# A change to a kernel

A Trainium2 kernel in raw Bass. Each change is traced through the code before it is run; then its result is given, and at the end why.

## The inputs

From the reference program:

~~~python
kernel_name = 'mk_flamingo_gated_d2_seqx_r4_c77a97'
~~~

The reference program's inputs, by name, type and shape:

~~~text
x: float32 [8, 256, 1024]
ctx_4096: float32 [8, 256, 1024]
g_xattn: float32 [2]
g_ffn: float32 [2]
L0_xattn_wq: float32 [1024, 1024]
L0_xattn_wk: float32 [256, 1024]
L0_xattn_wv: float32 [256, 1024]
L0_xattn_wo: float32 [1024, 1024]
L0_xattn_ln_w: float32 [1024]
L0_ffn_W_base: float32 [1024, 1024]
L0_ffn_b_base: float32 [1024]
L0_ffn_enc0: float32 [32, 1024]
L0_ffn_enc1: float32 [8, 1024]
L0_ffn_coefs0: float32 [3, 1024, 32]
L0_ffn_coefs1: float32 [3, 1024, 8]
L0_ffn_mask0: bool [3, 1024, 32]
L0_ffn_mask1: bool [3, 1024, 8]
L1_xattn_Wq: float32 [256, 256]
L1_xattn_bq: float32 [256]
L1_xattn_Wk: float32 [256, 256]
L1_xattn_bk: float32 [256]
L1_xattn_Wv: float32 [256, 256]
L1_xattn_bv: float32 [256]
L1_xattn_proj_k: float32 [1024, 64]
L1_xattn_proj_v: float32 [1024, 64]
L1_xattn_Wm: float32 [256, 256]
L1_xattn_bm: float32 [256]
L1_ffn_weight: float32 [1024, 1024]
~~~

## The kernel

This version passes the check below. Parts that the changes do not touch are left out, as marked.

~~~python
from contextlib import ExitStack
import numpy as np
import concourse.bass as bass
from concourse import mybir
F32 = mybir.dt.float32
F32R = mybir.dt.float32r
BF16 = mybir.dt.bfloat16
U8 = mybir.dt.uint8
U32 = mybir.dt.uint32
ALU = mybir.AluOpType
ACT = mybir.ActivationFunctionType
AX_X = mybir.AxisListType.X
ABSMAX = bass.bass_isa.ReduceOp.absmax
P = 128
B, S, D = 8, 256, 1024
TT = S // P
# ... lines 17 to 23 left out
HD1, NH1, NK1 = 16, 16, 64
HT1 = P // HD1
CT1 = S // P
R0, R1, NE = 32, 8, 3
RR = R0 + R1
LN_EPS = 1e-5
FP8_MAX = 448.0
HALF_N = 512
# ... lines 32 to 43 left out
class Quant:
    def __init__(self, nc, es):
        def sb(name, shape, dt=F32):
            return es.enter_context(nc.sbuf_tensor("z_" + name, shape, dt))
# ... lines 48 to 52 left out
        self.row_max = sb("row_max", [P, B, TT])
        self.mean = sb("mean", [P, B, TT])
        self.rstd = sb("rstd", [P, B, TT])
# ... lines 56 to 60 left out
        self.sb = sb
    def scale_of(self, nc, dve, m, done):
        dve.wait_ge(self.all_done, done)
        at = 3 * (done - 1)
# ... lines 65 to 87 left out
def setup_stage(nc, ctx, g_xattn, g_ffn):
    sh = Shared()
    sh.ident = ctx.enter_context(nc.sbuf_tensor("ident", [P, P], F32))
    sh.gates = ctx.enter_context(nc.sbuf_tensor("gates", [P, 4], F32))
    sh.gate_raw = ctx.enter_context(nc.sbuf_tensor("gate_raw", [P, 4], F32))
    sh.minus_half = ctx.enter_context(nc.sbuf_tensor("minus_half", [P, 4], F32))
    sh.ident_done = ctx.enter_context(nc.semaphore("ident_done"))
    sh.held = ctx.enter_context(nc.semaphore("held"))
    sh.gates_loaded = ctx.enter_context(nc.semaphore("gates_loaded"))
# ... lines 97 to 113 left out
        self.hi, self.lo = self.both[:, 0], self.both[:, 1]
class Rows:
    def __init__(self, nc, es):
        self.batches = es.enter_context(nc.sbuf_tensor("rows", [P, 2, TT, D], F32))
# ... lines 118 to 122 left out
def context_stage(nc, sh, c, scratch, wq, first_x, first_norm):
    SLOTS, GROUP = 4, B // 2
# ... lines 125 to 132 left out
    with ExitStack() as es:
        sems = []
        es.callback(lambda: free_semaphores(nc, sems))
        def sb(name, shape, dt=F32):
            return es.enter_context(nc.sbuf_tensor("c_" + name, shape, dt))
        def sem(name):
            sems.append(nc.alloc_semaphore("c_" + name))
            return sems[-1]
        raw = sb("raw", [P, SLOTS, D])
# ... lines 142 to 180 left out
        block = es.enter_context(nc.Block())
# ... lines 182 to 238 left out
        def _(pe):
# ... lines 240 to 244 left out
            def key_parts(b):
# ... lines 246 to 248 left out
                for kt in range(KT):
                    if kt % QK == 0:
                        pe.wait_ge(raw_lo, ctx_chunk(b, kt // QK) + 1)
                    for half in range(HALF0):
                        cols = slice(half * P, (half + 1) * P)
# ... lines 254 to 257 left out
            def value_parts(b, t):
                u, rows = b % 2, slice(t * P, (t + 1) * P)
# ... lines 260 to 316 left out
        def _(dve):
# ... lines 318 to 320 left out
            def low_weight(n, part, hi, lo):
                kts = slice(QK * part, QK * (part + 1))
                low_of(n, lo[:, kts, 0:KV0], hi[:, kts, 0:KV0], raw[:, n % SLOTS, :].rearrange("p (k o) -> p k o", k=QK))
# ... lines 324 to 344 left out
            def finish_v1(b):
# ... lines 346 to 348 left out
                for odd in range(2):
                    lo, hi = odd * NK1, (odd + 1) * NK1
# ... lines 351 to 406 left out
        def _(act):
            def high_weight(n, part, hi):
                kts = slice(QK * part, QK * (part + 1))
                act.wait_ge(raw_loaded[n % SLOTS], 16 * (n // SLOTS + 1))
                nc.scalar.copy(hi[:, kts, 0:KV0], raw[:, n % SLOTS, :].rearrange("p (k o) -> p k o", k=QK)).then_inc(raw_hi, 1)
# ... lines 412 to 448 left out
class Norm:
    def __init__(self, nc, es, name, sh):
        def sb(n, shape):
            return es.enter_context(nc.sbuf_tensor(f"{name}_{n}", shape, F32))
        def sem(n):
            return es.enter_context(nc.semaphore(f"{name}_{n}"))
        self.nc, self.sh = nc, sh
        self.stats = sb("stats", [P, TT, 2, 6])
        self.moments = sb("moments", [P, TT, 2])
        self.tmp = sb("tmp", [P, 4, TT])
        self.rstd = sb("rstd", [P, TT])
        self.stats_done = sem("stats_done")
        self.moments_done = sem("moments_done")
        self.rstd_steps = sem("rstd_steps")
        self.normed = sem("normed")
# ... lines 464 to 480 left out
    STEPS, STEPS_RMS = 2, 6
# ... lines 482 to 510 left out
class StreamNorm(Norm):
    def __init__(self, nc, es, name, sh):
        super().__init__(nc, es, name, sh)
        self.mean = es.enter_context(nc.sbuf_tensor(f"{name}_mean", [P, B, TT], F32))
        self.var = es.enter_context(nc.sbuf_tensor(f"{name}_var", [P, B, TT], F32))
        self.rstds = es.enter_context(nc.sbuf_tensor(f"{name}_rstds", [P, B, TT], F32))
# ... lines 517 to 519 left out
    def keep(self, dve, b):
        nc, at = self.nc, bass.ds(b, 1)
# ... lines 522 to 525 left out
    def rstd_of_batch(self, pool, b):
        nc, rstd = self.nc, self.rstds[:, bass.ds(b, 1), :].rearrange("p b t -> p (b t)")
# ... lines 528 to 533 left out
    def normalise_tile(self, b, t, x, out):
        at = bass.ds(b, 1)
        self.nc.vector.tensor_scalar(out[:, t, :], x[:, t, :], self.mean[:, at, t], self.rstds[:, at, t],
                                     ALU.subtract, ALU.mult).then_inc(self.normed, 1)
def plain(tile):
    return tile.bitcast(F32)
def attn0_stage(nc, sh, c, scratch, wq, rows, norm):
# ... lines 541 to 557 left out
    with ExitStack() as es:
        def sb(name, shape, dt=F32):
            return es.enter_context(nc.sbuf_tensor("a_" + name, shape, dt))
        def sem(name):
            return es.enter_context(nc.semaphore("a_" + name))
        x = rows.batches[:, 0]
        at = -(-nc.sbuf_base // 32) * 32
# ... lines 565 to 570 left out
        q_hi = sb("q_hi", [P, KT, S], F32R)
        q_lo = sb("q_lo", [P, KT, S], F32R)
# ... lines 573 to 580 left out
        recip = sb("recip", [P, 2, TT, JH0, HD0])
# ... lines 582 to 613 left out
        o_ready = sem("o_ready")
# ... lines 615 to 619 left out
        block = es.enter_context(nc.Block())
# ... lines 621 to 718 left out
        def _(pool):
# ... lines 720 to 729 left out
            def split_xT(b, u, piece):
                at = kts_of(piece)
# ... lines 732 to 760 left out
        def _(pe):
# ... lines 762 to 768 left out
            def turned_wide(b):
                pe.wait_ge(wide_ready, 2 * b)
                for m in range(2):
                    for t in range(TT):
                        at = (m * TT + t) * P
# ... lines 774 to 882 left out
        def _(dve):
# ... lines 884 to 891 left out
            def split_first(f):
                at = kts_of(f)
# ... lines 894 to 903 left out
            def centre(b, u, piece):
                raw = xT_raw[:, u, kts_of(piece), :]
                nc.vector.tensor_tensor(raw, raw, per_token[:, 0:1, :].broadcast_to([P, 2, S]), ALU.subtract
                                        ).then_inc(xT_centred, 1)
            def scale(b, u, piece):
                raw = xT_raw[:, u, kts_of(piece), :]
# ... lines 910 to 912 left out
            def maximum(b, n):
                dve.wait_ge(scores_full, UNITS * b + n + 1)
                bank = 2 * (n % 2)
# ... lines 916 to 1039 left out
def mid_stage(nc, sh, c, scratch, quant, w_out, w_ffn, rows, stream, x2_norm, attn1_bias):
    ident = sh.ident
    STEPS, STACK = 2 * B, 3 * RR
    with ExitStack() as es:
        sems = []
        es.callback(lambda: free_semaphores(nc, sems))
        def sb(name, shape, dt=F32):
            return es.enter_context(nc.sbuf_tensor("m_" + name, shape, dt))
        def sem(name):
            sems.append(nc.alloc_semaphore("m_" + name))
            return sems[-1]
# ... lines 1051 to 1053 left out
        at = -(-nc.sbuf_base // 32) * 32
# ... lines 1055 to 1060 left out
        xn = x[:, 0]
# ... lines 1062 to 1082 left out
        block = es.enter_context(nc.Block())
# ... lines 1084 to 1163 left out
        def _(pool):
            nc.gpsimd.memset(x2_norm.eps[:, :], LN_EPS).then_inc(x2_norm.eps_filled, 1)
            pool.wait_ge(x2_norm.eps_filled, 1)
            for kt in range(KT):
                for h in range(2):
                    cols = slice(h * HALF_N, (h + 1) * HALF_N)
# ... lines 1170 to 1193 left out
        def _(pe):
            def products(s, t, h):
                u, w = s % 2, (w_out if s < B else w_ffn)
                rows_t, cols = slice(t * P, (t + 1) * P), slice(h * HALF_N, (h + 1) * HALF_N)
# ... lines 1198 to 1243 left out
        def _(dve):
            def low_of_o(s):
                src = rows.batches[:, 0].rearrange("p t (k s) -> p (t k) s", s=S) if s == 0 else plain(a_lo)[:, s % 2]
                for n in range(4):
                    cols = slice(2 * n, 2 * n + 2)
# ... lines 1249 to 1251 left out
            def low_of_x(f):
                s = B + f
                for n in range(4):
                    cols = slice(2 * n, 2 * n + 2)
                    dve.wait_ge(a_high, 4 * s + n + 1)
                    nc.vector.tensor_tensor(a_lo[:, s % 2, cols, :].rearrange("p k n -> p (k n)"), psT[:, n, :],
                                            plain(a_hi)[:, s % 2, cols, :].rearrange("p k n -> p (k n)"),
                                            ALU.subtract).then_inc(a_low, 1)
            def evict(s, t, h):
                cols = slice(h * HALF_N, (h + 1) * HALF_N)
# ... lines 1262 to 1268 left out
            def moments(f):
# ... lines 1270 to 1278 left out
            def largest_weight(kt):
                dve.wait_ge(weight_loaded[kt % 2], 16 * (kt // 2 + 1))
                nc.vector.tensor_reduce(quant.w_max[:, kt:kt + 1], x[:, 1, kt % 2, :], AX_X, ALU.max,
                                        apply_absolute_value=True).then_inc(wmax_done, 1)
            def full_tile(kt):
                dve.wait_ge(base_loaded[kt % 2], 16 * (kt // 2 + 1))
                for h in range(2):
                    cols = slice(h * HALF_N, (h + 1) * HALF_N)
# ... lines 1287 to 1303 left out
            nc.vector.tensor_tensor(enc_raw.bitcast(F32R), enc_raw, plain(enc_stack)[0:RR, :], ALU.subtract).then_inc(parts_lo, 1)
# ... lines 1305 to 1326 left out
            nc.vector.tensor_scalar(bias, bias, sh.gates[:, 2:3], None, ALU.mult).then_inc(bias_gated, 1)
            for f in range(B):
# ... lines 1329 to 1352 left out
                last.then_inc(x2_norm.stats_done, 1)
                x2_norm.aggregate(dve, f)
                x2_norm.keep(dve, f)
                if f < QUANTISED:
                    largest_weight(2 * f)
                    largest_weight(2 * f + 1)
                    if f == QUANTISED - 1:
                        dve.wait_ge(wmax_done, KT)
                        nc.vector.tensor_reduce(quant.part_max[:, 1:2], quant.w_max[:, :], AX_X, ALU.max).then_inc(quant.part_done, 1)
# ... lines 1362 to 1364 left out
        def _(act):
            def high_of_o(s):
# ... lines 1367 to 1369 left out
                else:
                    act.wait_ge(rows.o_loaded, 16)
                for n in range(4):
                    cols = slice(2 * n, 2 * n + 2)
                    nc.scalar.copy(a_hi[:, s % 2, cols, :], src[:, cols, :]).then_inc(a_high, 1)
# ... lines 1375 to 1381 left out
            def high_tile(kt):
                for h in range(2):
                    cols = slice(h * HALF_N, (h + 1) * HALF_N)
                    act.wait_ge(full_ready, 2 * kt + h + 1)
                    nc.scalar.copy(w_ffn.hi[:, kt, cols], rows.blocks[kt % 2][:, cols]).then_inc(tile_hi, 1)
            def spread_weight(kt):
                act.wait_ge(wraw_loaded[kt % 2], 16 * (kt // 2 + 1))
                nc.scalar.mul(w_scaled[kt % 2], w_total[kt % 2], quant.scale[:, 1:2])
                nc.scalar.mul(w_total[kt % 2], w_total[kt % 2], quant.w_shift[:, :]).then_inc(w_spread, 1)
            high_of_o(0)
            act.wait_ge(small_loaded, 32)
            nc.scalar.copy(enc_stack[0:RR, :], enc_raw).then_inc(parts_hi, 1)
            nc.scalar.copy(update_stack[0:RR, :], update_raw).then_inc(parts_hi, 1)
# ... lines 1395 to 1418 left out
def attn1_stage(nc, sh, c, scratch, quant, x, x2_norm, bias):
    ident = sh.ident
    PAIRS1, STACKED, TILES = NH1 // 2, 3 * 2 * HD1, 4
# ... lines 1422 to 1424 left out
    QDMAS = 16 * PARTS * PJ
    BANKS = 2
# ... lines 1427 to 1433 stand in the diff
        def sem(name):
# ... lines 1435 to 1449 stand in the diff
        krep = sb("krep", [P, PAIRS1, NK1])
        kT = sb("kT", [P, 2, PAIRS1, 2, NK1], F32R)
        v1 = sb("v1", [P, 2, PAIRS1, 2 * HD1])
        negmax = sb("negmax", [P, 2, 4, 2, CT1, PJ])
# ... lines 1454 to 1465 stand in the diff
        psO = es.enter_context(nc.psum_tensor("b_psO", [P, HALF_N], F32))
        psM = es.enter_context(nc.psum_tensor("b_psM", [P, HALF_N], F32))
        psB = es.enter_context(nc.psum_tensor("b_psB", [P, HALF_N], F32))
        norm3 = Norm(nc, es, "b_norm3", sh)
        wm_loaded, mask_loaded, consts_loaded = sem("wm_loaded"), sem("mask_loaded"), sem("consts_loaded")
# ... lines 1471 to 1475 left out
        query_full, q_ready, q_lo_ready = sem("query_full"), sem("q_ready"), sem("q_lo_ready")
# ... lines 1477 to 1479 left out
        shift_stacked = [sem(f"shift_stacked{h}") for h in range(2)]
        psP_full, exp_done = sem("psP_full"), sem("exp_done")
# ... lines 1482 to 1487 stand in the diff
        def real(b):
            return 0 <= b < B
        def query_bank(a, k):
            return psQ[:, :] if a or k == 0 else psO[:, :] if k == 3 else psP[:, k - 1, :]
        def output_bank(b, k):
            return psQ[:, :] if b < B - 1 or k == 0 else psO[:, :] if k == 3 else psP[:, k - 1, :]
        def spread_bank(b, h, t):
# ... lines 1495 to 1500 stand in the diff
                if b:
                    sp.wait_ge(kbd_ready, CT1 * b)
                sp.dma_start(keys[:, :, :], scratch["k1"][b].rearrange("p (t k) -> p t k", t=CT1)).then_inc(keys_loaded, 16)
# ... lines 1504 to 1515 left out
            def stack_query(a, h):
                if a:
                    sp.wait_ge(psP_full, PJ * (TILES * (a - 1) + 2 * h + 2))
                sp.wait_ge(q_lo_ready, TILES * a + 2 * h + 2)
                cols, slots = slice(h * HALF_N, (h + 1) * HALF_N), slice(2 * h, 2 * h + 2)
                pairs = plain(q_stack).rearrange("p (t j) n -> p j t n", t=CT1)
                for part, src in enumerate((q_hi, q_lo, q_hi)):
                    for j in range(PJ):
                        sp.dma_start(pairs[part * 2 * HD1:(part + 1) * 2 * HD1, j, :, cols],
                                     plain(src)[j * 2 * HD1:(j + 1) * 2 * HD1, slots, :]).then_inc(q_stacked[h], 16)
            def stack_shift(a, h):
# ... lines 1527 to 1529 left out
                for e in range(2):
                    sp.dma_start(plain(q_stack)[STACKED + e:STACKED + e + 1, :, h * HALF_N:(h + 1) * HALF_N],
                                 plain(shift)[e * PAIRS1:(e + 1) * PAIRS1, h, :]).then_inc(shift_stacked[h], 16)
            load_keys(0)
            sp.dma_start(mask[:], c["head_mask"]).then_inc(mask_loaded, 16)
# ... lines 1535 to 1542 stand in the diff
                    load_rows(b + 1)
                    load_v1(b + 1)
                if k == 1 and real(b + 2):
                    load_keys(b + 2)
                if k == 2 and real(b + 1):
                    stack_query(b + 1, 0)
                if k == 0 and real(b):
# ... lines 1550 to 1554 left out
        @block.gpsimd
        def _(pool):
# ... lines 1557 to 1559 left out
            def block_keys(b):
                pool.wait_ge(keys_loaded, 16 * (b + 1))
# ... lines 1562 to 1572 stand in the diff
                rows = x[:, b, t, h * HALF_N:(h + 1) * HALF_N]
                nc.gpsimd.tensor_tensor(rows, rows, y[:, n % 2, :], ALU.add).then_inc(added, 1)
            def low_reciprocals(b, h):
# ... lines 1576 to 1581 stand in the diff
                sb_, sh_ = (b - 1, 1) if k == 0 else (b, 0)
                if k % 2 == 0 and real(sb_):
                    low_reciprocals(sb_, sh_)
                if real(b + 1):
                    low_query(b + 1, k)
# ... lines 1587 to 1595 stand in the diff
            for k in range(TILES):
                add_output(outputs + k, B - 1, *tile_of(k))
                if k == 0:
                    norm3.rstd_of(pool, B - 2, rms=False)
# ... lines 1600 to 1617 stand in the diff
                t, h = tile_of(k)
                n = 4 * (TILES * a + k) + i
                if i == 0:
                    pe.wait_ge(q_ready, TILES * a + k + 1)
# ... lines 1622 to 1627 left out
            def turn_shift(a, h):
                pe.wait_ge(max_ready, 4 * (TILES * a + 2 * h + 2))
                spread_tiles = 4 * a + 2 * h - 3
                if spread_tiles > 0:
                    pe.wait_ge(o_ready, spread_tiles)
# ... lines 1633 to 1635 left out
            def turned_scores(b, k, j):
# ... lines 1637 to 1643 left out
                if n == 0:
                    pe.wait_ge(q_ready, TILES)
# ... lines 1646 to 1670 left out
            def spread_reciprocals(b, h, t):
                n = 2 * b + h
                if t == 0:
                    pe.wait_ge(recip_low, n + 1)
                    pe.wait_ge(shift_ready, min(n + 2, 2 * B))
                    if n:
                        pe.wait_ge(o_ready, 2 * n)
                elif n == 2 * B - 1:
                    pe.wait_ge(max_ready, 4 * TILES * B)
                else:
                    pe.wait_ge(shift_ready, min(n + 3, 2 * B))
                    pe.wait_ge(o_ready, 2 * n + 1)
                bank = spread_bank(b, h, t)
                for part in range(2):
                    nc.tensor.matmul(bank[:, part * S:(part + 1) * S], spread[:, t, part, :], recip_hi[:, :], start=True, stop=False)
                    last = nc.tensor.matmul(bank[:, part * S:(part + 1) * S], spread[:, t, part, :], recip_lo[:, :],
                                            start=False, stop=True)
                last.then_inc(psB_full, 1)
            def output(n, b, t, h, dt):
                if dt == 0:
                    if n == 0:
# ... lines 1692 to 1704 stand in the diff
                for dt in range(CT1):
                    query(0, k, dt)
# ... lines 1707 to 1717 left out
            outputs = 0
            for b, k in STEPS[TILES:]:
# ... lines 1720 to 1724 left out
                if (b, k) == (0, 0):
                    pe.wait_ge(consts_loaded, 48)
                    pe.wait_ge(spread_ready, 1)
                for half in range(2):
# ... lines 1729 to 1733 left out
                    if half == 0:
                        if k == 1 and real(b):
                            turn_shift(b, 1)
                        if k == 3 and real(b + 1):
                            turn_shift(b + 1, 0)
                        for dt in range(CT1):
                            if put:
                                output(outputs, ob, t, h, dt)
                        outputs += put
                if spreads and k % 2:
                    spread_reciprocals(sb_, sh_, 1)
# ... lines 1745 to 1750 stand in the diff
                    spread_reciprocals(sb_, sh_, 0)
            for k in range(2):
                for dt in range(CT1):
                    output(outputs + k, B - 1, *tile_of(k), dt)
            for t in range(CT1):
                spread_reciprocals(B - 1, 1, t)
            for k in range(2, TILES):
                for dt in range(CT1):
                    output(outputs + k, B - 1, *tile_of(k), dt)
        @block.vector
        def _(dve):
            nc.vector.tensor_scalar(bm[:, :], bm[:, :], sh.gates[:, 1:2], None, ALU.mult).then_inc(bm_gated, 1)
            def normalise_x2(b, h):
                cols, at = slice(h * HALF_N, (h + 1) * HALF_N), bass.ds(b, 1)
                if b:
                    dve.wait_ge(query_full, TILES * (b - 1) + 2 * h + 2)
# ... lines 1767 to 1772 stand in the diff
                if a and i == 0 and t == 0:
                    dve.wait_ge(shift_full, 2 * (a - 1) + h + 1)
                dve.wait_ge(scores_full, n + 1)
                nc.vector.tensor_reduce(negmax[:, h, i, :, t, :], psS[:, n % BANKS, :].rearrange("p (e j k) -> p e j k", e=2, j=PJ),
                                        AX_X, ALU.max, negate=True).then_inc(max_ready, 1)
            def low_keys(b):
                dve.wait_ge(kT_high, b + 1)
                lo, hi = 2 * 2 * HD1, STACKED
# ... lines 1781 to 1784 left out
            def reciprocals(b, h):
# ... lines 1786 to 1790 left out
                nc.vector.reciprocal(recip[:, :], psM[:, 0:S]).then_inc(recip_ready, 1)
            def normalise_o(b, h, t):
# ... lines 1793 to 1797 left out
                nc.vector.tensor_tensor(o[:, t, h * HALF_N:(h + 1) * HALF_N], spread_bank(b, h, t), o_raw[:, 2 * h + t, :], ALU.mult
                                        ).then_inc(o_ready, 1)
            def stats_x3(b, adds=None):
                dve.wait_ge(added, adds or TILES * (b + 1))
                hold(dve, sh)
                norm3.stats_of(x[:, b], 0)
            def moments_x3(b):
                norm3.moments_of(dve, b, x[:, b], last_tile_only=True)
            def keep_x3(b):
                dve.wait_ge(norm3.rstd_steps, norm3.STEPS * (b + 1))
# ... lines 1808 to 1820 stand in the diff
                sa, sk = scored_tile(b, k)
                sb_, sh_ = ((b - 1, 1), (b - 1, 1), (b, 0), (b, 0))[k]
                scored, spreads = real(sa), real(sb_)
# ... lines 1824 to 1826 left out
                if spreads and k % 2 == 0:
                    reciprocals(sb_, sh_)
# ... lines 1829 to 1837 stand in the diff
                if k == 0 and b >= 0 and real(b + 1):
                    normalise_x2(b + 1, 1)
                if k == 2 and real(b + 2):
                    normalise_x2(b + 2, 0)
                if spreads:
                    normalise_o(sb_, sh_, k % 2)
                if k == 1 and real(b - 2):
# ... lines 1845 to 1871 stand in the diff
                act.wait_ge(krep_loaded, 16 * PARTS * CT1 * (b + 1))
                if b >= 2:
# ... lines 1874 to 1877 left out
                last.then_inc(kT_high, 1)
            def copy_query(a, k):
# ... lines 1880 to 1891 stand in the diff
                act.wait_ge(shift_full, 2 * a + h + 1)
                if a:
                    act.wait_ge(shift_stacked[h], 32 * a)
                nc.scalar.copy(shift[:, h, :], psB[0:NH1, :]).then_inc(shift_ready, 1)
# ... lines 1896 to 1901 left out
            def high_reciprocals(b, h):
                act.wait_ge(recip_ready, 2 * b + h + 1)
                nc.scalar.copy(recip_hi[:, :], recip[:, :]).then_inc(recip_high, 1)
            def copy_output(n, b, t, h):
                act.wait_ge(out_full, n + 1)
                if n >= 2:
                    act.wait_ge(added, n - 1)
                nc.scalar.activation(y[:, n % 2, :], output_bank(b, 2 * h + t), ACT.Identity, bias=bm[:, t:t + 1], scale=sh.gates[:, 1:2]
                                     ).then_inc(y_ready, 1)
            def copy_o(b, k):
                n = TILES * b + k
                act.wait_ge(psO_full, n + 1)
# ... lines 1914 to 1919 stand in the diff
                copy_query(0, k)
            act.wait_ge(consts_loaded, 48)
            act.wait_ge(ones_ready, 1)
# ... lines 1923 to 1929 stand in the diff
                if real(b):
                    exponential(b, k, 0)
                if k == 1 and real(b):
                    copy_shift(b, 1)
                if k == 3 and real(b + 1):
                    copy_shift(b + 1, 0)
                if real(b):
                    exponential(b, k, 1)
                if real(ob):
                    copy_output(outputs, ob, t, h)
                    outputs += 1
# ... lines 1941 to 1946 stand in the diff
                    high_keys(b + 1)
                if real(b + 1):
                    copy_query(b + 1, k)
                if real(b):
                    copy_o(b, k)
            high_reciprocals(B - 1, 1)
            for k in range(TILES):
                copy_output(outputs + k, B - 1, *tile_of(k))
def ffn1_stage(nc, sh, scratch, out, quant, x):
    TILES, Y_SLOTS, AHEAD = B * TT, 4, 3
    with ExitStack() as es:
        def sb(name, shape, dt=F32):
            return es.enter_context(nc.sbuf_tensor("q_" + name, shape, dt))
        def sem(name):
            return es.enter_context(nc.semaphore("q_" + name))
        quant.weight = sb("weight", [P, KT, D], BF16)
# ... lines 1963 to 1965 left out
        offset = sb("offset", [P, 2, B, TT])
# ... lines 1967 to 1985 left out
        block = es.enter_context(nc.Block())
        def rows_of(k, cols=slice(0, D)):
            return x[:, k // TT, k % TT, cols]
        @block.sync
        def _(sp):
            sp.dma_start(quant.weight[:, :, :], scratch["weight"].rearrange("k p d -> p k d")).then_inc(quant.weight_loaded, 16)
# ... lines 1992 to 2007 left out
        def _(pe):
# ... lines 2009 to 2011 left out
            pe.wait_ge(quant.weight_loaded, 16)
            pe.wait_ge(quant.all_done, 2)
# ... lines 2014 to 2037 left out
        def _(dve):
            nc.vector.tensor_reduce(quant.part_max[:, 0:1], quant.row_max[:, :, :].rearrange("p b t -> p (b t)"), AX_X,
                                    ALU.max).then_inc(quant.part_done, 1)
            dve.wait_ge(quant.part_done, 2)
            nc.vector.tensor_copy(max_wide[:, :], quant.part_max[:, 0:1].broadcast_to([P, P])).then_inc(max_spread, 1)
            dve.wait_ge(max_turned, 1)
            nc.vector.tensor_reduce(quant.all_max[:, 0:1], psY[:, 0, 0, 0:P], AX_X, ALU.max).then_inc(quant.all_done, 1)
            quant.scale_of(nc, dve, 0, 2).then_inc(quant.steps, 1)
# ... lines 2046 to 2053 left out
            dve.wait_ge(quant.steps, 7)
            nc.vector.tensor_tensor(out_scale[:, :], quant.inverse[:, 0:1], quant.inverse[:, 1:2], ALU.mult
                                    ).then_inc(quant.steps, 1)
            dve.wait_ge(quant.steps, 8)
            nc.vector.tensor_tensor(out_scale[:, :], out_scale[:, :], sh.gates[:, 3:4], ALU.mult).then_inc(out_scale_ready, 1)
# ... lines 2059 to 2073 left out
            def finish_right(k):
# ... lines 2075 to 2078 left out
                nc.vector.scalar_tensor_tensor(y[:, k % Y_SLOTS, right], psY[:, k % 2, 1, :], out_scale[:, 0:1], rows_of(k, right),
                                               op0=ALU.mult, op1=ALU.add).then_inc(right_ready, 1)
# ... lines 2081 to 2091 left out
        def _(act):
# ... lines 2093 to 2100 left out
            def copy_transposed(k):
# ... lines 2102 to 2104 left out
                nc.scalar.copy(xqT[:, k % 2, :], psT[:, k % 2, :]).then_inc(xqT_ready, 1)
# ... lines 2106 to 2120 left out
_NAMES = {"wk": "L0_xattn_wk", "wv": "L0_xattn_wv", "wq": "L0_xattn_wq", "wo": "L0_xattn_wo", "ln_w": "L0_xattn_ln_w",
# ... lines 2122 to 2126 left out
def build(nc, a, out):
# ... lines 2128 to 2136 left out
    with ExitStack() as es:
        sh = setup_stage(nc, es, a["g_xattn"], a["g_ffn"])
        quant = Quant(nc, es)
        x2_norm = StreamNorm(nc, es, "x2_norm", sh)
        attn1_bias = Attn1Bias(nc, es)
        at = -(-nc.sbuf_base // 32) * 32
        wide = SplitWeight(nc, es, "wide")
        stream = nc.alloc_sbuf_tensor_at("stream", [P, B, TT, D], F32, offset=at)
        with ExitStack() as early:
            rows = Rows(nc, early)
# ... lines 2147 to 2169 left out
def transposed_tiles(w):
    rows, columns = w.shape
# ... lines 2172 to 2174 left out
def layouts(inputs):
    lay, a = {}, {short: np.asarray(inputs[name]) for short, name in _NAMES.items()}
# ... lines 2177 to 2180 left out
    lay["wqT"] = transposed_tiles(by_tile).transpose(1, 0, 2)
# ... lines 2182 to 2188 left out
    lay["wq1T"] = transposed_tiles(a["Wq1"].reshape(HD1, NH1, S).transpose(1, 0, 2).reshape(S, S))
    lay["wm1T"] = transposed_tiles(a["Wm1"].reshape(S, HD1, NH1).transpose(0, 2, 1).reshape(S, S))
    lay.update(attn1_tables())
    lay["bq_col"] = a["bq1"].reshape(HD1, CT1, HT1).transpose(2, 0, 1).reshape(P, CT1)
    lay["bm_col"] = a["bm1"].reshape(CT1, P).T
    lay["rows1"] = np.stack([a[name].reshape(HD1, NH1).T.reshape(S) for name in ("bk1", "bv1")])[None]
    return lay
def attn1_tables():
# ... lines 2197 to 2203 stand in the diff
    col = np.arange(2 * HD1) % 8
    part, tile = np.arange(2), np.arange(CT1)
    code = 4 * part[:, None] + 2 * tile
    lay["sum_of"] = (col - col % 2 == code[None, :, :, None]) & (col % 2 == row[:, None, None, None] // NK1)
    group, within = row // (2 * HD1), row % (2 * HD1)
    out_head = np.arange(P) // HD1
    mine = group[:, None] == out_head // 2
    lay["spread"] = mine[:, None, None, :] & (within[:, None, None, None] == code.T[None, :, :, None] + out_head % 2)
    return {name: array.astype(np.float32) for name, array in lay.items()}
def kernel(**inputs):
# ... lines 2214 to 2217 left out
    for short, name in _NAMES.items():
# ... lines 2219 to 2222 left out
        args[short] = nc.dram_tensor("in_" + short, array.shape, mybir.dt.from_np(array.dtype), kind="ExternalInput").ap()
# ... lines 2224 to 2231 left out
~~~

## The check

Each version is built for the chip and then run in the instruction-level simulator with its race detector on. The run must end, and the outputs must be finite and agree with the reference within bounds. A version can fail by a data race, a semaphore race, a deadlock, NaN or inf, wrong values, a read of memory that it has not written, or a refusal by the build. The simulator fills memory that was never written with NaN and refuses most reads of bytes that still belong to an earlier tile.

## Change 1, to the kernel above

~~~diff
--- before.py
+++ after.py
@@ -1427,7 +1427,7 @@
     def tile_of(k):
         return k % CT1, k // CT1
     def output_of(b, k):
-        return (b - 1, *tile_of(k))
+        return (b - 1, *tile_of(k - 1)) if k else (b - 2, *tile_of(TILES - 1))
     with ExitStack() as es:
         def sb(name, shape, dt=F32):
             return es.enter_context(nc.sbuf_tensor("b_" + name, shape, dt))
@@ -1435,15 +1435,18 @@
             return es.enter_context(nc.semaphore("b_" + name))
         wmT = sb("wmT", [P, CT1, S])
         bq, bm, wqT = bias.q, bias.out, bias.wq
-        mask = sb("mask", [P, HT1, NK1])
+        mask = sb("mask", [P, HT1])
         row_mask = sb("row_mask", [P, 2])
         sum_of = sb("sum_of", [P, 2, CT1, 2 * HD1])
-        spread_raw = sb("spread_raw", [P, CT1, 2, P])
         spread = sb("spread", [P, CT1, 2, P], F32R)
-        xn = sb("xn", [P, CT1, D])
-        q = sb("q", [P, 2, HALF_N])
+        at = -(-nc.sbuf_base // 32) * 32
+        xn_lo = sb("xn_lo", [P, CT1, D], F32R)
+        o_lo = sb("o_lo", [P, CT1, D], F32R)
+        q_lo = sb("q_lo", [P, TILES, HALF_N], F32R)
+        xn = nc.alloc_sbuf_tensor_at("b_xn", [P, CT1, D], F32, offset=at)
+        q = nc.alloc_sbuf_tensor_at("b_q", [P, TILES, HALF_N], F32, offset=at + 2 * CT1 * D * 4)
+        o = nc.alloc_sbuf_tensor_at("b_o", [P, CT1, D], F32, offset=at + CT1 * D * 4)
         q_hi = sb("q_hi", [P, TILES, HALF_N], F32R)
-        q_lo = sb("q_lo", [P, TILES, HALF_N], F32R)
         q_stack = sb("q_stack", [P, PAIRS1, D], F32R)
         keys = sb("keys", [P, CT1, NK1])
         kbd = sb("kbd", [P, 2, CT1, HT1, NK1], F32R)
@@ -1454,12 +1457,18 @@
         shift = sb("shift", [NH1, 2, HALF_N], F32R)
         probT = sb("probT", [P, PJ, HALF_N])
         o_raw = sb("o_raw", [P, TILES, HALF_N])
-        recip = sb("recip", [P, S])
+        at_recip = -(-nc.sbuf_base // 32) * 32
+        recip_lo = sb("recip_lo", [P, S], F32R)
+        recip = nc.alloc_sbuf_tensor_at("b_recip", [P, S], F32, offset=at_recip)
         recip_hi = sb("recip_hi", [P, S], F32R)
-        recip_lo = sb("recip_lo", [P, S], F32R)
-        o = sb("o", [P, CT1, D])
-        x3n = sb("x3n", [P, TT, D])
+        xn_hi = sb("xn_hi", [P, CT1, D], F32R)
+        o_hi = sb("o_hi", [P, CT1, D], F32R)
+        w_hi = sb("w_hi", [P, 2, CT1, S], F32R)
+        w_lo = sb("w_lo", [P, 2, CT1, S], F32R)
         y = sb("y", [P, 2, HALF_N])
+        spread_raw = y[:, 0].rearrange("p (t e m) -> p t e m", t=CT1, e=2)
+        ends = sb("ends", [P, 2, TT])
+        apart = sb("apart", [P, 3, TT])
         psP = es.enter_context(nc.psum_tensor("b_psP", [P, 2, HALF_N], F32))
         psS = es.enter_context(nc.psum_tensor("b_psS", [P, BANKS, HALF_N], F32))
         psQ = es.enter_context(nc.psum_tensor("b_psQ", [P, HALF_N], F32))
@@ -1482,6 +1491,9 @@
         psO_full, o_copied, sums_full = sem("psO_full"), sem("o_copied"), sem("sums_full")
         recip_ready, recip_high, recip_low = sem("recip_ready"), sem("recip_high"), sem("recip_low")
         psB_full, o_ready = sem("psB_full"), sem("o_ready")
+        xn_high, xn_split, o_high, o_split = sem("xn_high"), sem("xn_split"), sem("o_high"), sem("o_split")
+        largest_done, ends_done = sem("largest_done"), sem("ends_done")
+        weight_high, weight_split = sem("weight_high"), sem("weight_split")
         out_full, y_ready, added = sem("out_full"), sem("y_ready"), sem("added")
         block = es.enter_context(nc.Block())
         STEPS = [(b, k) for b in range(-1, B) for k in range(TILES)]
@@ -1495,6 +1507,17 @@
             return psS[:, 0, :] if (b, h, t) == (B - 1, 1, 1) else psB[:, :]
         def scored_tile(b, k):
             return (b + 1, k - 1) if k else (b, TILES - 1)
+        def normalised(b, k):
+            return (b - 1 if k < 2 else b, 1 if k < 2 else 0, k % 2)
+        def step_before(b, k):
+            return (b, k - 1) if k else (b - 1, TILES - 1)
+        def split_o(b, k):
+            return 0 <= normalised(b, k)[0] < B - 1
+        def o_index(b, h, t):
+            return 4 * b + 2 * h + t
+        def xn_index(b, h):
+            return 2 * (2 * (b - 1) + h)
+        LAST = (B - 1, TILES - 1)
         @block.sync
         def _(sp):
             def load_keys(b):
@@ -1535,8 +1558,8 @@
             sp.dma_start(row_mask[:], c["row_mask"]).then_inc(consts_loaded, 16)
             load_rows(0)
             load_v1(0)
-            for tile, name in ((sum_of, "sum_of"), (spread_raw, "spread")):
-                sp.dma_start(tile[:], c[name]).then_inc(consts_loaded, 16)
+            for tile, name in ((sum_of[:], "sum_of"), (spread_raw, "spread")):
+                sp.dma_start(tile, c[name]).then_inc(consts_loaded, 16)
             sp.dma_start(wmT[:, :, :], c["wm1T"]).then_inc(wm_loaded, 16)
             for b, k in STEPS:
                 if k == 0 and b >= 0 and real(b + 1):
@@ -1562,11 +1585,11 @@
                 if b >= 2:
                     pool.wait_ge(scores_full, 4 * TILES * (b - 1))
                 for t in range(CT1):
-                    nc.gpsimd.tensor_tensor(kbd[:, b % 2, t], mask[:, :, :], keys[:, t, :].unsqueeze(1).broadcast_to([P, HT1, NK1]),
+                    nc.gpsimd.tensor_tensor(kbd[:, b % 2, t], mask[:, :].unsqueeze(2).broadcast_to([P, HT1, NK1]), keys[:, t, :].unsqueeze(1).broadcast_to([P, HT1, NK1]),
                                             ALU.mult).then_inc(kbd_ready, 1)
             def low_query(a, k):
                 pool.wait_ge(q_ready, TILES * a + k + 1)
-                nc.gpsimd.tensor_tensor(q_lo[:, k, :], q[:, k % 2, :], plain(q_hi)[:, k, :], ALU.subtract
+                nc.gpsimd.tensor_tensor(q_lo[:, k, :], q[:, k, :], plain(q_hi)[:, k, :], ALU.subtract
                                         ).then_inc(q_lo_ready, 1)
             def add_output(n, b, t, h):
                 pool.wait_ge(y_ready, n + 1)
@@ -1576,6 +1599,15 @@
                 n = 2 * b + h
                 pool.wait_ge(recip_high, n + 1)
                 nc.gpsimd.tensor_tensor(recip_lo[:, :], recip[:, :], plain(recip_hi)[:, :], ALU.subtract).then_inc(recip_low, 1)
+            def low_o(b, h, t):
+                n = o_index(b, h, t)
+                cols = slice(h * HALF_N, (h + 1) * HALF_N)
+                pool.wait_ge(o_high, n + 1)
+                nc.gpsimd.tensor_tensor(o_lo[:, t, cols], o[:, t, cols], plain(o_hi)[:, t, cols], ALU.subtract
+                                        ).then_inc(o_split, 1)
+            def low_weight(w, raw):
+                pool.wait_ge(weight_high, w + 1)
+                nc.gpsimd.tensor_tensor(w_lo[:, w], raw[:, :, :], plain(w_hi)[:, w], ALU.subtract).then_inc(weight_split, 1)
             block_keys(0)
             outputs = 0
             for b, k in STEPS:
@@ -1587,9 +1619,17 @@
                 if k == 2 and real(b + 2):
                     block_keys(b + 2)
                 ob, t, h = output_of(b, k)
+                if (b, k) == (0, 0):
+                    low_weight(0, wqT)
+                    low_weight(1, wmT)
                 if real(ob):
                     add_output(outputs, ob, t, h)
                     outputs += 1
+                if (b, k) == LAST:
+                    add_output(outputs, B - 2, *tile_of(TILES - 1))
+                    outputs += 1
+                if split_o(*step_before(b, k)):
+                    low_o(*normalised(*step_before(b, k)))
                 if k == 2 and real(b - 2):
                     norm3.rstd_of(pool, b - 2, rms=False)
             low_reciprocals(B - 1, 1)
@@ -1600,18 +1640,30 @@
             norm3.rstd_of(pool, B - 1, rms=False)
         @block.tensor
         def _(pe):
+            def three_parts(bank, w, dt, rows, moving):
+                hi, lo = moving
+                nc.tensor.matmul(bank, w_hi[:, w, dt, rows], hi, start=(dt == 0), stop=False)
+                nc.tensor.matmul(bank, w_hi[:, w, dt, rows], lo, start=False, stop=False)
+                return nc.tensor.matmul(bank, w_lo[:, w, dt, rows], hi, start=False, stop=(dt == CT1 - 1))
             def query(a, k, dt):
                 t, h = tile_of(k)
-                if dt == 0:
+                if dt == 0 and a == 0:
                     pe.wait_ge(x2_norm.normed, 4 * a + 2 * h + 2)
+                elif dt == 0:
+                    pe.wait_ge(weight_split, 1)
+                    pe.wait_ge(xn_split, xn_index(a, h) + 2)
                 if dt == 0 and a:
                     done = [output_of(*step)[0] for step in STEPS[:STEPS.index((a - 1, k)) + 1]]
                     if sum(map(real, done)):
                         pe.wait_ge(y_ready, sum(map(real, done)))
                     else:
                         pe.wait_ge(q_ready, TILES * a + k)
-                last = nc.tensor.matmul(query_bank(a, k), wqT[:, dt, t * P:(t + 1) * P], xn[:, dt, h * HALF_N:(h + 1) * HALF_N],
-                                        start=(dt == 0), stop=(dt == CT1 - 1))
+                rows, cols = slice(t * P, (t + 1) * P), slice(h * HALF_N, (h + 1) * HALF_N)
+                if a == 0:
+                    last = nc.tensor.matmul(query_bank(a, k), wqT[:, dt, rows], xn[:, dt, cols],
+                                            start=(dt == 0), stop=(dt == CT1 - 1))
+                else:
+                    last = three_parts(query_bank(a, k), 0, dt, rows, (xn_hi[:, dt, cols], xn_lo[:, dt, cols]))
                 if dt == CT1 - 1:
                     last.then_inc(query_full, 1)
             def scores(a, k, i):
@@ -1692,13 +1744,20 @@
                         pe.wait_ge(wm_loaded, 16)
                     elif n <= TILES * (B - 1):
                         pe.wait_ge(y_ready, n)
-                    pe.wait_ge(q_ready, min(TILES * (b + 2) + 2 * h + t, TILES * B))
+                    pe.wait_ge(q_ready, min(TILES * (b + 2) + 2 * h + t + 1, TILES * B))
                     if n >= TILES * (B - 1):
                         pe.wait_ge(exp_done, PJ * TILES * B)
                         pe.wait_ge(o_copied, TILES * B)
-                    pe.wait_ge(o_ready, 4 * b + 2 * h + 2)
-                last = nc.tensor.matmul(output_bank(b, 2 * h + t), wmT[:, dt, t * P:(t + 1) * P], o[:, dt, h * HALF_N:(h + 1) * HALF_N],
-                                        start=(dt == 0), stop=(dt == CT1 - 1))
+                    if n >= TILES * (B - 1):
+                        pe.wait_ge(o_ready, 4 * b + 2 * h + 2)
+                    else:
+                        pe.wait_ge(weight_split, 2)
+                        pe.wait_ge(o_split, 4 * b + 2 * h + 2)
+                bank, rows, cols = output_bank(b, 2 * h + t), slice(t * P, (t + 1) * P), slice(h * HALF_N, (h + 1) * HALF_N)
+                if n >= TILES * (B - 1):
+                    last = nc.tensor.matmul(bank, wmT[:, dt, rows], o[:, dt, cols], start=(dt == 0), stop=(dt == CT1 - 1))
+                else:
+                    last = three_parts(bank, 1, dt, rows, (o_hi[:, dt, cols], o_lo[:, dt, cols]))
                 if dt == CT1 - 1:
                     last.then_inc(out_full, 1)
             def first(k):
@@ -1745,6 +1804,9 @@
                 for dt in range(CT1):
                     if asked:
                         query(b + 1, k, dt)
+                    elif (b, k) == LAST:
+                        output(outputs, B - 2, *tile_of(TILES - 1), dt)
+                outputs += (b, k) == LAST
                 if turned:
                     values(b, k)
                 if spreads and k % 2 == 0:
@@ -1767,6 +1829,12 @@
                 for t in range(TT):
                     nc.vector.tensor_scalar(xn[:, t, cols], x[:, b, t, cols], x2_norm.mean[:, at, t], x2_norm.rstds[:, at, t],
                                             ALU.subtract, ALU.mult).then_inc(x2_norm.normed, 1)
+            def low_xn(b, h):
+                cols = slice(h * HALF_N, (h + 1) * HALF_N)
+                for t in range(TT):
+                    dve.wait_ge(xn_high, xn_index(b, h) + t + 1)
+                    nc.vector.tensor_tensor(xn_lo[:, t, cols], xn[:, t, cols], plain(xn_hi)[:, t, cols], ALU.subtract
+                                            ).then_inc(xn_split, 1)
             def maximum(a, k, i):
                 t, h = tile_of(k)
                 n = 4 * (TILES * a + k) + i
@@ -1808,13 +1876,22 @@
                 at = bass.ds(b, 1)
                 nc.vector.tensor_copy(quant.mean[:, at, :].rearrange("p b t -> p (b t)"), norm3.moments[:, :, 0])
                 nc.vector.tensor_copy(quant.rstd[:, at, :].rearrange("p b t -> p (b t)"), norm3.rstd[:, :])
-            def normalise_x3(b, t):
-                nc.vector.tensor_scalar(x3n[:, t, :], x[:, b, t, :], norm3.moments[:, t, 0:1], norm3.rstd[:, t:t + 1],
-                                        ALU.subtract, ALU.mult).then_inc(norm3.normed, 1)
-            def largest_x3(b, t):
-                dve.wait_ge(norm3.normed, TT * b + t + 1)
-                nc.vector.tensor_reduce(quant.row_max[:, bass.ds(b, 1), t], x3n[:, t, :], AX_X, ALU.max,
-                                        apply_absolute_value=True)
+            def ends_x3(b, t):
+                if b:
+                    dve.wait_ge(largest_done, 4 * b)
+                nc.vector.tensor_reduce(ends[:, 0, t:t + 1], x[:, b, t, :], AX_X, ALU.max).then_inc(ends_done, 1)
+                nc.vector.tensor_reduce(ends[:, 1, t:t + 1], x[:, b, t, :], AX_X, ALU.min).then_inc(ends_done, 1)
+            def largest_x3(b):
+                dve.wait_ge(ends_done, 2 * TT * (b + 1))
+                dve.wait_ge(norm3.rstd_steps, norm3.STEPS * (b + 1))
+                mean = norm3.moments[:, :, 0]
+                nc.vector.tensor_tensor(apart[:, 0, :], ends[:, 0, :], mean, ALU.subtract).then_inc(largest_done, 1)
+                nc.vector.tensor_tensor(apart[:, 1, :], mean, ends[:, 1, :], ALU.subtract).then_inc(largest_done, 1)
+                dve.wait_ge(largest_done, 4 * b + 2)
+                nc.vector.tensor_tensor(apart[:, 2, :], apart[:, 0, :], apart[:, 1, :], ALU.max).then_inc(largest_done, 1)
+                dve.wait_ge(largest_done, 4 * b + 3)
+                nc.vector.tensor_tensor(quant.row_max[:, bass.ds(b, 1), :].rearrange("p b t -> p (b t)"), apart[:, 2, :],
+                                        norm3.rstd[:, :], ALU.mult).then_inc(largest_done, 1)
             for h in range(2):
                 normalise_x2(0, h)
             for b, k in STEPS:
@@ -1829,9 +1906,7 @@
                 if k == 1 and real(b - 2):
                     stats_x3(b - 2)
                 if k == 3 and real(b - 2):
-                    keep_x3(b - 2)
-                    for t in range(TT):
-                        normalise_x3(b - 2, t)
+                    ends_x3(b - 2, 0)
                 if scored:
                     maximum(sa, sk, 2)
                     maximum(sa, sk, 3)
@@ -1845,27 +1920,30 @@
                     moments_x3(b - 2)
                 if k == (1 if b >= 0 else 2) and real(b + 1):
                     low_keys(b + 1)
+                if k == 1 and b >= 0 and real(b + 1):
+                    low_xn(b + 1, 1)
+                if k == 3 and real(b + 2):
+                    low_xn(b + 2, 0)
                 if k == 3 and real(b - 2):
-                    for t in range(TT):
-                        largest_x3(b - 2, t)
+                    ends_x3(b - 2, 1)
+                    keep_x3(b - 2)
+                    largest_x3(b - 2)
             reciprocals(B - 1, 1)
             stats_x3(B - 2)
             moments_x3(B - 2)
             for t in range(CT1):
                 normalise_o(B - 1, 1, t)
+            for t in range(TT):
+                ends_x3(B - 2, t)
             keep_x3(B - 2)
-            for t in range(TT):
-                normalise_x3(B - 2, t)
-            for t in range(TT):
-                largest_x3(B - 2, t)
+            largest_x3(B - 2)
             stats_x3(B - 1, TILES * B - 1)
+            ends_x3(B - 1, 0)
             dve.wait_ge(added, TILES * B)
             moments_x3(B - 1)
+            ends_x3(B - 1, 1)
             keep_x3(B - 1)
-            for t in range(TT):
-                normalise_x3(B - 1, t)
-            for t in range(TT):
-                largest_x3(B - 1, t)
+            largest_x3(B - 1)
         @block.scalar
         def _(act):
             def high_keys(b):
@@ -1880,12 +1958,12 @@
                 t, h = tile_of(k)
                 n = TILES * a + k
                 act.wait_ge(query_full, n + 1)
-                if n >= 2:
-                    act.wait_ge(q_lo_ready, n - 1)
+                if a:
+                    act.wait_ge(q_lo_ready, n - TILES + 1)
                 if a:
                     act.wait_ge(q_stacked[h], QDMAS * a)
                     act.wait_ge(scores_full, 4 * (n - TILES + 1))
-                for dst in (q[:, k % 2, :], q_hi[:, k, :]):
+                for dst in (q[:, k, :], q_hi[:, k, :]):
                     last = nc.scalar.activation(dst, query_bank(a, k), ACT.Identity, bias=bq[:, t:t + 1])
                 last.then_inc(q_ready, 1)
             def copy_shift(a, h):
@@ -1914,6 +1992,17 @@
                 if n >= TILES:
                     act.wait_ge(o_ready, n - TILES + 1)
                 nc.scalar.copy(o_raw[:, k, :], psO[:, :]).then_inc(o_copied, 1)
+            def high_xn(b, h):
+                cols = slice(h * HALF_N, (h + 1) * HALF_N)
+                for t in range(TT):
+                    act.wait_ge(x2_norm.normed, 4 * b + 2 * h + t + 1)
+                    nc.scalar.copy(xn_hi[:, t, cols], xn[:, t, cols]).then_inc(xn_high, 1)
+            def high_o(b, h, t):
+                cols = slice(h * HALF_N, (h + 1) * HALF_N)
+                act.wait_ge(o_ready, o_index(b, h, t) + 1)
+                nc.scalar.copy(o_hi[:, t, cols], o[:, t, cols]).then_inc(o_high, 1)
+            def high_weight(w, raw):
+                nc.scalar.copy(w_hi[:, w], raw[:, :, :]).then_inc(weight_high, 1)
             act.wait_ge(bm_gated, 1)
             outputs = 0
             for k in range(3):
@@ -1923,7 +2012,11 @@
             high_keys(0)
             copy_shift(0, 0)
             copy_query(0, 3)
+            high_weight(0, wqT)
+            high_xn(1, 0)
             nc.scalar.copy(spread[:, :, :, :], spread_raw[:, :, :, :]).then_inc(spread_ready, 1)
+            act.wait_ge(wm_loaded, 16)
+            high_weight(1, wmT)
             for b, k in STEPS[TILES:]:
                 ob, t, h = output_of(b, k)
                 sb_, sh_ = (b - 1, 1) if k == 0 else (b, 0)
@@ -1941,6 +2034,15 @@
                 if real(b):
                     exponential(b, k, 2)
                     exponential(b, k, 3)
+                if split_o(*step_before(b, k)):
+                    high_o(*normalised(*step_before(b, k)))
+                if k == 1 and real(b + 1):
+                    high_xn(b + 1, 1)
+                if k == 3 and real(b + 2):
+                    high_xn(b + 2, 0)
+                if (b, k) == LAST:
+                    copy_output(outputs, B - 2, *tile_of(TILES - 1))
+                    outputs += 1
                 if k % 2 == 0 and real(sb_):
                     high_reciprocals(sb_, sh_)
                 if k == 1 and real(b + 1):
@@ -2197,7 +2299,7 @@
     row, head = np.arange(P), np.arange(HT1)
     pair, odd = head % (HT1 // 2), head // (HT1 // 2)
     block = (row[:, None] // HD1 == 2 * pair + odd) * HD1 ** -0.5
-    lay = {"head_mask": np.broadcast_to(block[:, :, None], (P, HT1, NK1))}
+    lay = {"head_mask": block}
     rows = (row[:, None] // HD1 % 2 == np.arange(2)) * HD1 ** -0.5
     rows[6 * HD1:] = row[6 * HD1:, None] - 6 * HD1 == np.arange(2)
     lay["row_mask"] = rows
~~~

### Trace

1. The diff in order.
- `output_of` moves each output one step later.
- `mask` shrinks to [P, HT1]. `spread_raw` becomes a view of `y[:, 0]`, and `x3n` goes.
- `xn`, `q`, `o` and `recip` are placed over `xn_lo`, `q_lo`, `o_lo` and `recip_lo`.
- New buffers: `xn_lo`, `o_lo`, `xn_hi`, `o_hi`, `w_hi`, `w_lo`, `ends`, `apart`.
- New semaphores: `xn_high`, `xn_split`, `o_high`, `o_split`, `largest_done`, `ends_done`, `weight_high`, `weight_split`.
- New index helpers and `LAST`. The sync DMAs take APs.
- Pool: broadcast mask, `q[:, k]`, `low_o`, `low_weight`, and an extra add at `LAST`.
- PE: `three_parts` in `query` and `output`, new waits, and an extra output at `LAST`.
- DVE: `low_xn`, and `ends_x3`/`largest_x3` in place of the `x3n` pair.
- Act: `high_xn`, `high_o`, `high_weight`, a new `copy_query` wait, and an extra copy at `LAST`.
- Host: `head_mask` becomes [P, HT1].

2. Space. The old changed buffers total 2048+2048+8192+4096+8192+2048+8192+8192 = 43008 B. The new ones total 32+24576+1024+16384+8192+64 = 50272 B, so growth is 7264 B. The stage's printed buffers come to about 142976 B, and the region that `wide` and `stream` share to 65536 B, giving 208512. `ident`, `wq`, norms and `Quant` add roughly 3900, some on lines left out. That gives about 212400 against the about 208 KiB that the Trainium skill's SBUF page leaves usable. It is tight, and the printed lines show no overflow.

3. Aliases. `xn` sits at `at`, `o` at `at + 8192` and `q` at `at + 16384`, matching the allocation order `xn_lo`, `o_lo`, `q_lo` of 8192 B each. Does the in-place `q_lo` lose data? `copy_query(1, 0)` has n = 4 and waits `q_lo_ready` 1, `q_stacked[0]` at `QDMAS` and `scores_full` 4. The subtraction and the DMAs that read the slot are therefore over. Closed.

4. `recip` over `recip_lo`. Could `reciprocals(n)` overwrite bytes PE still reads for t = 1? DVE runs `normalise_o(..., 1)` of the previous half, which consumes that spread product, in the odd step before the next `reciprocals`. Its wait stands on lines left out, but the tile it reads is that product. No fault is shown.

5. `spread_raw` in `y[:, 0]` has 2·2·128 = 512 elements, one slot. Act waits `consts_loaded` 48, copies it to `spread`, and only later writes `y` in `copy_output`. Closed: `copy_output` first waits `out_full`, which PE raises only after its wait for `spread_ready` 1, the copy's own increment.

6. The `xn` chain. `low_xn(1, 0)` runs on DVE at (-1,3) and waits `xn_high` 1 and 2. Those come from `high_xn(1, 0)` in the Act prologue, after `normed` 5 and 6 from `normalise_x2(1, 0)` at (-1,2). `query(1, 0)` asks `xn_split` 0 + 2 = 2. For a middle trip, `query(4, 2)` asks 2·(2·3+1)+2 = 16, which `low_xn(4, 1)` reaches at step (3,1). `query(7, 2)` asks the last count, 28, reached at (6,1). Counts agree.

7. The `o` chain. `normalise_o(0,0,1)` runs at (0,3) and its split at (1,0). The output of (0, tile 0) at (1,1) asks `o_split` 2, which is met. At the end, (6,1,1) is normalised at (7,1) and split at (7,2), bringing `o_split` to 28. The extra output n = 27 at `LAST` asks 28. On Act, PE and Pool the counter reaches 28 before the tail. No fault in the counts.

8. PSUM. Output (b', tile j) follows `query(b'+2, j)` in `psQ`, and the wait `TILES * (b + 2) + 2 * h + t + 1` counts exactly that copy. Closed.

9. The weight split is a new dependency of every query with a ≥ 1. PE has `pe.wait_ge(weight_split, 1)` at dt = 0. The only increments are in Pool's `low_weight`, which first waits `weight_high`. Act reaches `high_weight(0, wqT)` after `copy_query(0, 3)`, so `weight_high` gets its 1. When does Pool reach `low_weight`? The Pool loop body reads, in order:
`if k % 2 == 0 and real(sb_): low_reciprocals(sb_, sh_)`
`if real(b + 1): low_query(b + 1, k)`
then `block_keys`, then `ob, t, h = output_of(b, k)`, then `if (b, k) == (0, 0): low_weight(0, wqT)`.

10. By hand for Pool.
- Steps (-1,0) to (-1,3) run `low_query(0, 0..3)` with `q_ready` 1 to 4. The prologue queries have a = 0 and need no split weight, so these pass.
- Step (0,0): `sb_` is -1, so there is no `low_reciprocals`. Then `low_query(1, 0)` issues `pool.wait_ge(q_ready, TILES * 1 + 0 + 1)` = 5.
- `low_weight` lies behind that wait on the same queue.

11. Who makes `q_ready` 5? Only `copy_query` increments it, once per call. Four calls belong to batch 0, and the fifth is `copy_query(1, 0)` at Act's step (0,0). It waits `query_full` 5. Only `query` increments `query_full`, and its fifth firing is the last matmul of `query(1, 0)`, issued by PE at step (0,0) through `query(b + 1, k, dt)`. That call first waits `weight_split` 1, which is still 0.

12. Could anything break the ring? `weight_split` has no other increment, and `query(1, 0)` has no path around the wait because `elif dt == 0` holds for a = 1. Pool's code is one in-order stream, and a wait ahead of `low_weight` holds it. The ring is Pool (`q_ready` 5), Act (`query_full` 5), PE (`weight_split` 1), back to Pool. It does not depend on timing.

13. The remaining places, briefly. `ends_x3`/`largest_x3` use (max − mean) and (mean − min) times `rstd`, the same largest magnitude up to rounding, with `largest_done` advancing 4 per batch. The mask broadcast gives the same values. Neither fails before step (0,0).

14. Weighing. Space is tight but not shown to overflow, and the alias and count suspicions closed as far as the lines show. The ring of steps 9 to 12 is certain on every schedule and is met at step (0,0), before any output is formed. The forecast is a deadlock.

Verdict before the run: it deadlocks (chance of passing: 3 in 100).

### Result

The version deadlocked.

~~~text
DeadlockException: Deadlock detected!
simulate(): machine quiescent with 23 timeline(s) still parked — deadlock:
  core 0 I-10111: parked on SemWait { wait: SyncWait { sync_type: semaphore, id: 213, ant_name: Some("b_weight_split"), wait_mode: sem_ge_imm, wait_value: Some(1), wait_reg: None }, receive_overhead_ns: 12 }
  core 0 I-12036: parked on SemWait { wait: SyncWait { sync_type: semaphore, id: 190, ant_name: Some("b_scores_full"), wait_mode: sem_ge_imm, wait_value: Some(17), wait_reg: None }, receive_overhead_ns: 7 }
  core 0 I-12822: parked on SemWait { wait: SyncWait { sync_type: semaphore, id: 185, ant_name: Some("b_query_full"), wait_mode: sem_ge_imm, wait_value: Some(5), wait_reg: None }, receive_overhead_ns: 4 }
[cut]
~~~

## Trying a fix

Steps 9 to 12 found it: the message's first line is PE in `query(1, 0)`, on `b_weight_split` 1, and its `b_query_full` 5 is Act's `copy_query(1, 0)`. `low_weight` must precede Pool's wait for `q_ready` 5; the end of step (-1,3) does.

~~~diff
--- before.py
+++ after.py
@@ -1620,5 +1620,5 @@
                     block_keys(b + 2)
                 ob, t, h = output_of(b, k)
-                if (b, k) == (0, 0):
+                if (b, k) == (-1, TILES - 1):
                     low_weight(0, wqT)
                     low_weight(1, wmT)
~~~

Pool now splits both weights after `low_query(0, 3)`. Its waits, `weight_high` 1 and 2, come from Act's prologue, which already had to finish before `copy_query(1, 0)` could give `q_ready` 5, so Pool gains no later dependency. `w_lo` has its own bytes, and no count changes. The remaining risk is a fault the deadlock hid: the reuse of `o` by `normalise_o`, whose wait is left out, or the moved outputs. The printed counts agree, so passing is likely. Chance of passing: 85 in 100.

The patched version passed the check.

The run confirms that the ring is gone and that no second fault shows in the simulator; the patched version was not run on a chip. The patch cures the fault: Pool's early waits are on Act's prologue, which `q_ready` 5 already presupposed, so Pool takes on no wait for later work, and no part of the change is given up. The head of step (0,0), before `low_query`, would do as well. The reuse of `o` still rests partly on left-out lines.

## Why change 1 failed

The rule that decides the case comes from the code: each stream blocks at its own wait, so a signal placed behind a wait that depends, directly or through other engines, on its consumer's wait for that signal never comes. The ring holds on every schedule, so a chip would hang too (not run). Before the change, `query` read `wqT` directly, and none of its own waits was on a semaphore that Pool's loop raises.

The trace in hindsight. Steps 9 to 12 decided it, and they hold.

Recounted: `xn_split` 16 for `query(4, 2)` and 28 for `query(7, 2)`, `o_split` 28 for n = 27, and growth 50272 − 43008 = 7264 B all hold.

Step 2's totals and step 4's wait rested on left-out lines. The failing version reached simulation, so space is settled. The patched version keeps every alias, PSUM and count change, and its pass closes those doubts in the simulator only.

To carry over. When a change adds a signal to an engine's stream, list the waits ahead of it on that queue and check that none of them depends, directly or through other engines, on a wait for that signal.
